# A change to a kernel

A Trainium2 kernel in raw Bass. Each change is traced through the code before it is run; then its result is given, and at the end why.

## The inputs

From the reference program:

~~~python
kernel_name = 'mk_adaln_ffn_d2_seqx_r4_f29fa9'
~~~

The reference program's inputs, by name, type and shape:

~~~text
x: float32 [8, 256, 1024]
condB_thresholds: float32 [8]
condB_deltas: float32 [8]
condB_zeropoints: float32 [8]
itok_B_0_2: int32 [8]
L0_ffn_router_w: float32 [4, 1024]
L0_ffn_A: float32 [4, 16, 1024]
L0_ffn_B: float32 [4, 1024, 16]
L1_cond_W: float32 [1024, 1024]
L1_cond_lora_A: float32 [5, 1024, 32]
L1_cond_lora_B_w: float32 [1024, 32]
L1_ffn_gate: float32 [8, 16]
L1_ffn_kernel: float32 [1024, 1024]
L1_ffn_bias: float32 [1024]
L1_ffn_lora_A: float32 [16, 32, 1024]
L1_ffn_lora_B: float32 [16, 1024, 32]
L1_ffn_lora_A_shared: float32 [32, 1024]
L1_ffn_lora_B_shared: float32 [1024, 32]
~~~

## The kernel

This version passes the check below. Parts that the changes do not touch are left out, as marked.

~~~python
import numpy as np
import concourse.bass as bass
from concourse import mybir
F32 = mybir.dt.float32
F32R = mybir.dt.float32r
I16 = mybir.dt.int16
I32 = mybir.dt.int32
U8 = mybir.dt.uint8
ALU = mybir.AluOpType
ACT = mybir.ActivationFunctionType
AX = mybir.AxisListType.X
P = 128
BATCH = 8
TOK = 256
TT = TOK // P
D = 1024
KT = D // P
G = 8
E, R0 = 4, 16
ER = E * R0
RT = ER + E
R = 32
NL = 16
RG = P // NL
NG = R // RG
LAB = 5
HALF = D // 2
HALVES = 2
STEPS = HALVES * KT
BG = P // R
LEVELS = 63.0
TOP_K = 2.0
LORA0 = 4.0
LORA1 = 0.5
def build(nc, a, out_t, itok):
    arena = [(nc.sbuf_base + 31) // 32 * 32]
    def place(name, shape, dt, at=None, after=0):
# ... lines 38 to 44 left out
    p_hi, _ = place("p_hi", [P, HALVES, KT, HALF], F32R)
# ... lines 46 to 48 left out
    val, _ = place("val", [P, 3, KT, TOK], F32)
    absx, _ = place("absx", [P, KT, TOK], F32)
    level, _ = place("level", [P, 2, KT, TOK], I16)
    inside, _ = place("inside", [P, 2, KT, TOK], U8)
    xq, _ = place("xq", [P, 2, KT, TOK], F32)
# ... lines 54 to 56 left out
    ub, ub_at = place("ub", [P, 2, KT, 2 * R], F32)
    tb, tb_at = place("tb", [P, 2, D], F32)
    uall, _ = place("uall", [P, BATCH, KT, R], F32)
    ra, _ = place("ra", [P, KT, RT], F32)
    bet, _ = place("bet", [P, KT, 2 * ER], F32)
    mg, _ = place("mg", [P, TT, 2 * ER], F32)
    zt, zt_at = place("zt", [P, 2, TOK], F32)
    bu, _ = place("bu", [P, 2, 2 * R], F32)
    ident, _ = place("ident", [P, P], F32R)
    bias, _ = place("bias", [P, KT], F32)
    par, _ = place("par", [P, 3, G], F32)
    thr, _ = place("thr", [P, G], F32)
    inv, _ = place("inv", [P, G], F32)
    shift, _ = place("shift", [P, G], F32)
    unshift, _ = place("unshift", [P, G], F32)
    width, _ = place("width", [P, G], F32)
    before, _ = place("before", [P, TT, E, E], F32)
    lg, _ = place("lg", [P, TT, E], F32)
    beats, _ = place("beats", [P, TT, E, E], F32)
    ties, _ = place("ties", [P, TT, E, E], F32)
    rank, _ = place("rank", [P, TT, E], F32)
    best, _ = place("best", [P, TT], F32)
    gap, _ = place("gap", [P, TT, E], F32)
    expo, _ = place("expo", [P, TT, E], F32)
    gates, _ = place("gates", [P, TT, E], F32)
    total, _ = place("total", [P, TT], F32)
    itok_sb, _ = place("itok_sb", [1, BATCH], I32)
    gate_rep, _ = place("gate_rep", [P, BATCH], F32)
    gsel, _ = place("gsel", [P, RG], F32)
    gmix, _ = place("gmix", [P, BATCH, RG], F32)
    la, _ = place("la", [P, NG, D], F32, p_hi_at)
    lb, _ = place("lb", [P, NG, D], F32, p_lo_at)
    kst, _ = place("kst", [P, KT, HALF], F32, p_hi_at, half_bytes)
    aefft, _ = place("aefft", [P, KT, BATCH * R], F32, p_lo_at, half_bytes)
    alt, _ = place("alt", [P, BATCH // BG, D], F32, p_lo_at, half_bytes + KT * BATCH * R * 4)
    kp_hi, _ = place("kp_hi", [P, KT, HALF], F32R, x_hi_at)
    kp_lo, _ = place("kp_lo", [P, KT, HALF], F32R, x_lo_at)
    w_bytes = KT * P * 4
    w_hi = [place(f"w_hi{i}", [P, KT, P], F32R, xbuf_at, 2 * i * w_bytes)[0] for i in range(2)]
    w_lo = [place(f"w_lo{i}", [P, KT, P], F32R, xbuf_at, (2 * i + 1) * w_bytes)[0] for i in range(2)]
    wst, _ = place("wst", [P, KT, P], F32, ub_at)
    ident_raw, _ = place("ident_raw", [P, P], F32, zt_at)
    tst, _ = place("tst", [P, 2, D], F32, tb_at)
    bw, _ = place("bw", [P, KT, P], F32)
    cbd, _ = place("cbd", [P, BATCH // BG, P], F32, zt_at, TOK * 4)
    bdmask, _ = place("bdmask", [P, P], F32, zt_at, P * 4)
    bet_hi, _ = place("bet_hi", [P, KT, 2 * ER], F32R, xbuf_at, KT * TOK * 4)
    bet_lo, _ = place("bet_lo", [P, KT, 2 * ER], F32R, xbuf_at, KT * TOK * 4 + KT * 2 * ER * 4)
    assert arena[0] <= nc.sbuf_usable_end, (arena[0], nc.sbuf_usable_end)
    t_dram = nc.dram_tensor("t_dram", (BATCH, 2 * R, D), F32).ap()
    bank = [nc.alloc_psum_tensor(f"bank{i}", [P, HALF], F32)[:] for i in range(8)]
    obank, sbank = bank[0:4], bank[4:6]
    zbank, midbank = bank[6], bank[7]
    misc, cbank = zbank, midbank
    mgbank = midbank[:, HALF // 2:HALF]
    sem = nc.alloc_semaphore
    consts_in, lora_in, lb_in, shared_in, bw_in, itok_in, alt_in, ra_in = (
        sem(n) for n in ("consts_in", "lora_in", "lb_in", "shared_in", "bw_in", "itok_in", "alt_in", "ra_in"))
    xq_in = [sem("xq_in0"), sem("xq_in1")]
    k_in, w_in = sem("k_in"), sem("w_in")
    xbuf_in = [sem("xbuf_in0"), sem("xbuf_in1")]
    ub_in = [sem("ub_in0"), sem("ub_in1")]
    tb_in = [sem("tb_in0"), sem("tb_in1")]
    t_stored, v_stored = [sem("t_stored0"), sem("t_stored1")], sem("v_stored")
    out_stored = [sem("out_stored0"), sem("out_stored1")]
    ident_made = sem("ident_made")
    tables, table_step, gmix_made = sem("tables"), sem("table_step"), sem("gmix_made")
    afull, afree, tfull = sem("afull"), sem("afree"), sem("tfull")
    cfull, cbd_made = sem("cfull"), sem("cbd_made")
    vfull, v_made = sem("vfull"), sem("v_made")
    t_made = sem("t_made")
    kfull, k_sum, kp_hi_made, kp_lo_made = sem("kfull"), sem("k_sum"), sem("kp_hi_made"), sem("kp_lo_made")
    w_hi_made, w_lo_made = sem("w_hi_made"), sem("w_lo_made")
    ufull, u_made = sem("ufull"), sem("u_made")
    ofull, p_hi_made, ofree = sem("ofull"), sem("p_hi_made"), sem("ofree")
# ... lines 132 to 135 left out
    mg_made, mgt_full, mgt_made = sem("mg_made"), sem("mgt_full"), sem("mgt_made")
# ... lines 137 to 140 left out
    zfull, zt_made = sem("zfull"), sem("zt_made")
    XPARTS = 2
    XK = KT // XPARTS
    RING = len(obank)
    N_CONST = 7
    AHEAD = 5
    TAKEN = [2, 1, 2, 1, 2, 1, 2, 1, 1, 1, 1, 1, 1, 1, 0, 1] + [0 if i % 5 == 4 else 1 for i in range(50)]
    ORDER = [(c, g) for c in range(BATCH) for g in range(G)]
    SLOTS = STEPS + BATCH * KT
    TAKEN += [0] * (SLOTS - len(TAKEN))
    assert AHEAD + sum(TAKEN) == len(ORDER)
    starts = [AHEAD + sum(TAKEN[:i]) for i in range(SLOTS + 1)]
    GROUPS = [ORDER[starts[i]:starts[i + 1]] for i in range(SLOTS)] + [[]]
    DONE = [max(i for i in range(SLOTS) if (c, G - 1) in GROUPS[i]) for c in range(BATCH)]
    MID = {d + 1: c for c, d in enumerate(DONE)}
    GATE = {d + 2: c for c, d in enumerate(DONE)}
    TURN = {d + 3: c for c, d in enumerate(DONE)}
    OUT = {d + 4 if c < 2 else max(d + 4, STEPS + (c - 1) * KT): c for c, d in enumerate(DONE)}
    XAT, ZAT, ZEND = (3, 5), 5, KT - 1
    def slot(b, j):
        return STEPS + b * KT + j
    def acc(c):
# ... lines 163 to 167 left out
    w_v = a["w"].rearrange("(o p) (i c) -> i p o c", p=P, c=P)
    k_v = a["k"].rearrange("(o p) (h c) -> h p o c", p=P, c=HALF)
    with nc.allow_non_contiguous_dma(reason="rows of 1 KB and small constants"), nc.Block() as block:
# ... lines 171 to 176 left out
                pool.dma_start(xq[:, c % 2], x_v[:, :, c * TOK:(c + 1) * TOK]).then_inc(xq_in[c % 2], 16)
        @block.sync
        def _(sp):
            for dst, name in ((par, "par"), (gate_rep, "gate_rep"), (gsel, "gsel"), (bdmask, "bdmask"), (ident_raw, "ident"),
                              (before, "before"), (bias, "bias")):
                sp.dma_start(dst, a[name]).then_inc(consts_in, 16)
            sp.dma_start(tst[2 * R:3 * R, 0], a["as"]).then_inc(shared_in, 16)
            sp.dma_start(tst[2 * R:3 * R, 1], a["bst"]).then_inc(shared_in, 16)
            sp.dma_start(kst, k_v[0]).then_inc(k_in, 16)
            sp.dma_start(la, a["la"]).then_inc(lora_in, 16)
            sp.dma_start(itok_sb, itok).then_inc(itok_in, 16)
            sp.dma_start(bw, a["bw"]).then_inc(bw_in, 16)
            sp.dma_start(wst, w_v[0]).then_inc(w_in, 16)
            sp.dma_start(lb, a["lb"]).then_inc(lb_in, 16)
            sp.dma_start(ra, a["ra"]).then_inc(ra_in, 16)
            sp.dma_start(bet, a["bet"]).then_inc(ra_in, 16)
            sp.wait_ge(itok_in, 16)
            label = [sp.value_load(itok_sb[0:1, b:b + 1], min_val=0, max_val=LAB - 1) for b in range(BATCH)]
            for b in range(BATCH):
                sp.dma_start(alt[b % BG * R:(b % BG + 1) * R, b // BG],
                             a["alt"][bass.ds(label[b], 1)].rearrange("o r i -> (o r) i")).then_inc(alt_in, 16)
            for g in range(NG):
                sp.wait_ge(t_made, 2 * (g + 1))
                for b in range(BATCH):
                    sp.dma_start(t_dram[b, g * RG:(g + 1) * RG], tst[b * RG:(b + 1) * RG, g % 2]).then_inc(t_stored[g % 2], 16)
            def adapters(b):
                s = b % 2
                sp.dma_start(ub[:, s, :, 0:R], uall[:, b]).then_inc(ub_in[s], 16)
                sp.dma_start(ub[:, s, :, R:2 * R], a["al"][bass.ds(label[b], 1)].rearrange("o p k r -> p (o k) r")).then_inc(ub_in[s], 16)
            def rows(b):
                sp.dma_start(tb[0:2 * R, b % 2], t_dram[b]).then_inc(tb_in[b % 2], 16)
            for n in range(1, STEPS):
                sp.wait_ge(w_hi_made, n)
                sp.wait_ge(w_lo_made, n)
                sp.wait_ge(ufull, min(n, KT))
                sp.dma_start(wst, w_v[n % KT]).then_inc(w_in, 16)
                if n == 1:
                    sp.wait_ge(kp_hi_made, KT)
                    sp.wait_ge(kp_lo_made, KT)
                    sp.wait_ge(vfull, 1)
                    sp.dma_start(kst, k_v[1]).then_inc(k_in, 16)
                if n == KT + 1:
                    sp.wait_ge(v_made, HALVES)
                    for b in range(BATCH):
                        sp.dma_start(t_dram[b, R:2 * R], tst[3 * R:4 * R, 0]).then_inc(v_stored, 16)
                if n == KT + 2:
                    for s in range(2):
                        sp.wait_ge(t_stored[s], 16 * BATCH * NG // 2)
                    sp.wait_ge(v_stored, 16 * BATCH)
                    for b in range(2):
                        rows(b)
            sp.wait_ge(w_hi_made, STEPS)
            sp.wait_ge(w_lo_made, STEPS)
            sp.wait_ge(u_made, KT)
            for b in range(2):
                adapters(b)
            sp.wait_ge(ofull, STEPS - 1)
            sp.dma_start(xbuf[:, 0], x_v[:, :, 0:TOK]).then_inc(xbuf_in[0], 16)
            sp.wait_ge(bpfull, HALVES)
# ... lines 236 to 252 left out
        def _(act):
# ... lines 254 to 275 left out
            def quant(c, g):
                if c == 0 and g == 0:
                    levels(0, 0)
                    magnitude(0)
                if g + 1 < G:
                    levels(c, g + 1)
                elif c + 1 < BATCH:
                    levels(c + 1, 0)
                raise_levels(c, g)
                if c and g == 0:
                    magnitude(c)
            def weight_hi(n):
                act.wait_ge(w_in, 16 * (n + 1))
                if n >= 2:
                    act.wait_ge(ofull, n - 1)
                nc.scalar.activation(w_hi[n % 2], wst, ACT.Copy).then_inc(w_hi_made, 1)
            def kp_split(h):
                for o in range(KT):
                    act.wait_ge(k_sum, h * KT + o + 1)
# ... lines 295 to 303 left out
                nc.scalar.activation(expo, gap, ACT.Exp).then_inc(exp_made, 1)
            def gated_out(c):
                act.wait_ge(mgt_full, c + 1)
                if c >= 2:
                    act.wait_ge(ofull, STEPS + (c - 1) * KT)
                nc.scalar.activation(zt[2 * R:P, c % 2], mgbank[ER:2 * ER, 0:TOK], ACT.Copy).then_inc(mgt_made, 1)
            def gated_steps(k):
                if k in OUT:
                    gated_out(OUT[k])
# ... lines 313 to 324 left out
            def bp_out(s):
                for h in range(HALVES):
                    act.wait_ge(bpfull, h + 1)
                    act.wait_ge(v_stored, 16 * BATCH)
                    nc.scalar.activation(tb[2 * R:P, s, h * HALF:(h + 1) * HALF], sbank[h][ER:2 * ER], ACT.Copy).then_inc(bp_made, 1)
            def rows_out(n):
                g, h = divmod(n, HALVES)
                act.wait_ge(tfull, n + 1)
                if g >= 2 and h == 0:
                    act.wait_ge(t_stored[g % 2], 16 * BATCH * (g // 2))
                nc.scalar.activation(tst[0:2 * R, g % 2, h * HALF:(h + 1) * HALF], obank[n % RING][0:2 * R],
                                     ACT.Copy).then_inc(t_made, 1)
            act.wait_ge(tables, 1)
            nc.scalar.activation(ident, ident_raw, ACT.Copy).then_inc(ident_made, 1)
            quant(*ORDER[0])
            kp_split(0)
            weight_hi(0)
            quant(*ORDER[1])
            for m in range(KT // 2):
                act.wait_ge(afull, m + 1)
                for i in range(2):
                    last = nc.scalar.activation(
                        aefft[:, 2 * m + i].rearrange("p (b g r) -> p b g r", b=BATCH, g=NG),
                        obank[m][:, i * BATCH * R:(i + 1) * BATCH * R].rearrange("p (g b r) -> p b g r", g=NG, b=BATCH), ACT.Copy)
                last.then_inc(afree, 1)
            quant(*ORDER[2])
            for n in range(NG * HALVES):
                rows_out(n)
                if n == NG:
                    quant(*ORDER[3])
            quant(*ORDER[4])
            v_rows(0)
            for c, g in GROUPS[0]:
                quant(c, g)
            for n in range(STEPS):
# ... lines 360 to 368 left out
                gated_steps(n)
                act.wait_ge(ofull, n + 1)
                if n == STEPS - 1:
                    nc.scalar.activation(bet_hi, bet, ACT.Copy).then_inc(bet_hi_made, 1)
                nc.scalar.activation(p_hi[:, h, i], obank[n % RING], ACT.Copy).then_inc(p_hi_made, 1)
                if n == KT - 1:
                    kp_split(1)
                    v_rows(1)
            bu_out(0)
            for p in range(XPARTS):
                x_part(0, p)
            bp_out(0)
            TAKES = [[], [0], [1], [2], [3], [4], [5], [6, 7]]
            for b in range(BATCH):
                for j in range(KT):
                    if j == 0:
                        act.wait_ge(zfull, b + 1)
                        if b >= 2:
                            act.wait_ge(ofull, STEPS + (b - 1) * KT)
                        nc.scalar.activation(zt[0:2 * R, b % 2], zbank[0:2 * R, 0:TOK], ACT.Copy).then_inc(zt_made, 1)
                    if b == 0 and j == 1:
                        bp_out(1)
                    for c, g in GROUPS[slot(b, j) + 1]:
                        quant(c, g)
                    for m in TAKES[j]:
                        act.wait_ge(ofull, STEPS + b * KT + m + 1)
                        nc.scalar.activation(xbuf[:, b % 2, m], obank[m % RING][:, 0:TOK], ACT.Identity,
                                             bias=bias[:, m:m + 1]).then_inc(ofree, 1)
# ... lines 397 to 402 left out
        def _(dve):
# ... lines 404 to 424 left out
                                               ALU.is_gt, ALU.mult).then_inc(q_made, 1)
            def quant(c, g):
                value(c, g)
                if g + 1 < G:
                    mask(c, g + 1)
                if g:
                    merge(c, g)
                if g + 1 == G:
                    finish(c)
            def weight_lo(n):
                dve.wait_ge(w_hi_made, n + 1)
                if n >= 2:
                    dve.wait_ge(ofull, n - 1)
                nc.vector.tensor_tensor(w_lo[n % 2], wst, w_hi[n % 2].bitcast(F32), ALU.subtract).then_inc(w_lo_made, 1)
            def k_add(h):
                for o in range(KT):
                    dve.wait_ge(kfull, h * KT + o + 1)
                    nc.vector.tensor_tensor(kst[:, o], sbank[o % 2], kst[:, o], ALU.add).then_inc(k_sum, 1)
            def kp_lo_part(h):
                for o in range(KT):
                    dve.wait_ge(kp_hi_made, h * KT + o + 1)
                    nc.vector.tensor_tensor(kp_lo[:, o], kst[:, o], kp_hi[:, o].bitcast(F32), ALU.subtract).then_inc(kp_lo_made, 1)
            dve.wait_ge(consts_in, 16 * N_CONST)
            nc.vector.tensor_tensor(gmix, gate_rep.unsqueeze(2).to_broadcast([P, BATCH, RG]),
                                    gsel.unsqueeze(1).to_broadcast([P, BATCH, RG]), ALU.mult).then_inc(gmix_made, 1)
            nc.vector.max(thr, par[:, 0])
            nc.vector.reciprocal(inv, par[:, 1])
            nc.vector.tensor_scalar(width, par[:, 1], LEVELS, None, ALU.mult)
            nc.vector.tensor_tensor(shift, par[:, 1], par[:, 2], ALU.mult).then_inc(table_step, 1)
            dve.wait_ge(table_step, 1)
            nc.vector.tensor_scalar(unshift, shift, -1.0, None, ALU.mult).then_inc(tables, 1)
            nc.vector.memset(mg[:, :, 0:ER], 0.0).then_inc(mg_zeroed, 1)
            GATE_STEPS = 10
            def gate(c):
                done = [0]
# ... lines 460 to 487 left out
                nc.vector.tensor_tensor(x_lo[:, c % 2, part], xbuf[:, c % 2, part], x_hi[:, c % 2, part].bitcast(F32),
                                        ALU.subtract).then_inc(x_lo_made, 1)
            quant(*ORDER[0])
            dve.wait_ge(k_in, 16)
            k_add(0)
            kp_lo_part(0)
            weight_lo(0)
            quant(*ORDER[1])
            quant(*ORDER[2])
            dve.wait_ge(cfull, 1)
            for q in range(BATCH // BG):
                last = nc.vector.scalar_tensor_tensor(cbd[:, q], cbank[:, q * P:(q + 1) * P], LORA1, bdmask, ALU.mult, ALU.mult)
            last.then_inc(cbd_made, 1)
            quant(*ORDER[3])
            quant(*ORDER[4])
            for n in range(STEPS):
                h, i = divmod(n, KT)
                if n == KT - 1:
                    dve.wait_ge(k_in, 32)
                    k_add(1)
                for c, g in GROUPS[n]:
                    quant(c, g)
                if n in GATE:
# ... lines 511 to 515 left out
                    nc.vector.tensor_tensor(bet_lo, bet, bet_hi.bitcast(F32), ALU.subtract).then_inc(bet_lo_made, 1)
                dve.wait_ge(p_hi_made, n + 1)
                nc.vector.tensor_tensor(p_lo[:, h, i], obank[n % RING], p_hi[:, h, i].bitcast(F32), ALU.subtract).then_inc(ofree, 1)
                if n == KT - 1:
                    weight_lo(KT)
                    kp_lo_part(1)
            for p in range(XPARTS):
                x_part(0, p)
            for b in range(BATCH):
# ... lines 525 to 531 left out
        @block.tensor
        def _(pe):
            mm = nc.tensor.matmul
            gm = gmix.rearrange("p b r -> p (b r)")
            pe.wait_ge(gmix_made, 1)
            def k_update(h):
                for o in range(KT):
                    if o >= 2:
                        pe.wait_ge(k_sum, h * KT + o - 1)
                    elif h:
                        pe.wait_ge(u_made, KT - 1 + o)
                    mm(sbank[o % 2], tst[2 * R:3 * R, 0, o * P:(o + 1) * P], tst[2 * R:3 * R, 1, h * HALF:(h + 1) * HALF],
                       start=True, stop=True).then_inc(kfull, 1)
            def v_product(h):
                pe.wait_ge(k_sum, (h + 1) * KT)
                if h == 0:
# ... lines 548 to 552 left out
                last.then_inc(vfull, 1)
            pe.wait_ge(shared_in, 32)
            pe.wait_ge(k_in, 16)
            k_update(0)
            pe.wait_ge(lora_in, 16)
            for o in range(KT):
                at = o % 2 * BATCH * R
# ... lines 560 to 573 left out
                if n >= RING:
                    pe.wait_ge(t_made, n - RING + 1)
                mm(obank[n % RING][0:2 * R], gm, lb[:, g, h * HALF:(h + 1) * HALF], start=True, stop=True).then_inc(tfull, 1)
            pe.wait_ge(ra_in, 32)
            def mid(c):
                pe.wait_ge(q_made, c + 1)
                if c:
                    pe.wait_ge(mgt_made, c)
                for t in range(TT):
                    for k in range(KT):
# ... lines 584 to 593 left out
            def z_begin(c):
                t = c % 2
                pe.wait_ge(ub_in[t], 32 * (c // 2 + 1))
                pe.wait_ge(ra_in, 32)
                if c:
                    pe.wait_ge(zt_made, c)
                    pe.wait_ge(bu_made, c)
# ... lines 601 to 606 left out
            def z_end(c):
                pe.wait_ge(bu_made, c + 1)
                pe.wait_ge(mgt_made, c + 1)
                mm(zbank[0:2 * R, 0:TOK], bu[2 * R:P, c % 2], zt[2 * R:P, c % 2], start=False, stop=True).then_inc(zfull, 1)
            pe.wait_ge(ident_made, 1)
            pe.wait_ge(alt_in, 16 * BATCH)
            pe.wait_ge(cbd_made, 1)
            for n in range(STEPS):
                h, i = divmod(n, KT)
                if n in MID:
                    mid(MID[n])
                if h == 0:
                    pe.wait_ge(w_in, 16 * (n + 1))
                    if i < 2:
                        pe.wait_ge(k_sum, KT - 1 + i)
                    else:
                        pe.wait_ge(u_made, i - 1)
                    for o in range(KT):
                        mm(sbank[i % 2][:, 0:BATCH * R], wst[:, o], aefft[:, o], start=o == 0, stop=False)
                    for q in range(BATCH // BG):
                        last = mm(sbank[i % 2][:, q * P:(q + 1) * P], alt[:, q, i * P:(i + 1) * P], cbd[:, q],
                                  start=False, stop=q == BATCH // BG - 1)
                    last.then_inc(ufull, 1)
                if n == KT - 1:
                    k_update(1)
                pe.wait_ge(w_lo_made, n + 1)
                if n < RING:
                    pe.wait_ge(t_made, NG * HALVES - RING + 1 + n)
# ... lines 635 to 642 left out
                        mm(obank[n % RING][:, i * P % HALF:i * P % HALF + P], ident, ident, start=False, stop=False)
                    last = mm(obank[n % RING], w_lo[n % 2][:, o], kp_hi[:, o], start=False, stop=o == KT - 1)
                last.then_inc(ofull, 1)
                if n == KT - 1:
                    v_product(1)
                if n in TURN:
                    gated_turn(TURN[n])
            z_begin(0)
            pe.wait_ge(bet_lo_made, 1)
# ... lines 652 to 660 left out
            for b in range(BATCH):
                s = b % 2
                pe.wait_ge(x_lo_made, (b + 1) * XPARTS)
                for j in range(KT):
                    if slot(b, j) in MID:
                        mid(MID[slot(b, j)])
                    h, at = j // (KT // 2), j % (KT // 2) * P
                    pe.wait_ge(ofree, STEPS + b * KT + j - RING + 1)
                    o = obank[j % RING][:, 0:TOK]
                    for k in range(KT):
                        mm(o, p_hi[:, h, k, at:at + P], x_hi[:, s, k], start=k == 0, stop=False)
                        mm(o, p_hi[:, h, k, at:at + P], x_lo[:, s, k], start=False, stop=False)
                        mm(o, p_lo[:, h, k, at:at + P], x_hi[:, s, k], start=False, stop=False)
                    if j == 0:
                        pe.wait_ge(zt_made, b + 1)
                        pe.wait_ge(tb_in[s], 16 * (b // 2 + 1))
                        pe.wait_ge(bp_made, HALVES * min(b + 1, 2))
                    mm(o, tb[:, s, j * P:(j + 1) * P], zt[:, s], start=False, stop=True).then_inc(ofull, 1)
                    if slot(b, j) in TURN:
                        gated_turn(TURN[slot(b, j)])
                    if b + 1 < BATCH and j == ZAT:
                        z_begin(b + 1)
                    if b + 1 < BATCH and j == ZEND:
                        z_end(b + 1)
def kernel(**inputs):
    import concourse.bacc as bacc
    from concourse.bass_utils import run_bass_kernel_spmd
# ... lines 688 to 690 left out
    before = np.broadcast_to((i4[None, :] < i4[:, None]).astype(np.float32), (P, TT, E, E))
    arrays = {
# ... lines 693 to 695 left out
        "bet": c(np.tile(v["L0_ffn_B"].reshape(E, KT, P, R0).transpose(2, 1, 0, 3).reshape(P, KT, ER), (1, 1, 2))),
# ... lines 697 to 702 left out
        "gate_rep": c(np.tile(v["L1_ffn_gate"].T, (RG, 1))),
        "bw": c(np.tile(v["L1_cond_lora_B_w"].reshape(KT, P, R).transpose(1, 0, 2), (1, 1, BG))),
# ... lines 705 to 714 left out
    aps = {k: nc.dram_tensor(f"{k}_in", x.shape, mybir.dt.from_np(x.dtype), kind="ExternalInput").ap() for k, x in arrays.items()}
    out_t = nc.dram_tensor("out_t", (D, BATCH * TOK), F32, kind="ExternalOutput").ap()
# ... lines 717 to 721 left out
~~~

## The check

Each version is built for the chip and then run in the instruction-level simulator with its race detector on. The run must end, and the outputs must be finite and agree with the reference within bounds. A version can fail by a data race, a semaphore race, a deadlock, NaN or inf, wrong values, a read of memory that it has not written, or a refusal by the build. The simulator fills memory that was never written with NaN and refuses most reads of bytes that still belong to an earlier tile. The race detector takes semaphore waits and drains, with what follows from them, as order. Queue order serves between TensorE's matmuls and transposes, except in the row-tile case below; on another engine it does not order a compute instruction's write after an earlier compute instruction's read, whatever the distance. It also counts as data races, when nothing orders them, two engines on one PSUM bank and 32-partition quadrant, reads included; two matmuls from different row tiles of one tiling mode into one bank and quadrant; and two Pool instructions in which different Q7 cores both read or both write the same 16 partitions, the cores being counted from each operand's start partition. A wait on an engine's compute instruction covers its earlier compute instructions. Most reads of SBUF or PSUM bytes last written under another tensor's name are refused, padding included.

## Change 1, to the kernel above

~~~diff
--- before.py
+++ after.py
@@ -58,7 +58,7 @@
     tb, tb_at = place("tb", [P, 2, D], F32)
     uall, _ = place("uall", [P, BATCH, KT, R], F32)
     ra, _ = place("ra", [P, KT, RT], F32)
-    bet, _ = place("bet", [P, KT, 2 * ER], F32)
+    bet, bet_at = place("bet", [P, KT, 2 * ER], F32)
     mg, _ = place("mg", [P, TT, 2 * ER], F32)
     zt, zt_at = place("zt", [P, 2, TOK], F32)
     bu, _ = place("bu", [P, 2, 2 * R], F32)
@@ -83,7 +83,7 @@
     itok_sb, _ = place("itok_sb", [1, BATCH], I32)
     gate_rep, _ = place("gate_rep", [P, BATCH], F32)
     gsel, _ = place("gsel", [P, RG], F32)
-    gmix, _ = place("gmix", [P, BATCH, RG], F32)
+    gmix, _ = place("gmix", [P, RG, BATCH], F32)
     la, _ = place("la", [P, NG, D], F32, p_hi_at)
     lb, _ = place("lb", [P, NG, D], F32, p_lo_at)
     kst, _ = place("kst", [P, KT, HALF], F32, p_hi_at, half_bytes)
@@ -94,7 +94,7 @@
     w_bytes = KT * P * 4
     w_hi = [place(f"w_hi{i}", [P, KT, P], F32R, xbuf_at, 2 * i * w_bytes)[0] for i in range(2)]
     w_lo = [place(f"w_lo{i}", [P, KT, P], F32R, xbuf_at, (2 * i + 1) * w_bytes)[0] for i in range(2)]
-    wst, _ = place("wst", [P, KT, P], F32, ub_at)
+    wst = [place(f"wst{i}", [P, KT, P], F32, at)[0] for i, at in enumerate((ub_at, bet_at))]
     ident_raw, _ = place("ident_raw", [P, P], F32, zt_at)
     tst, _ = place("tst", [P, 2, D], F32, tb_at)
     bw, _ = place("bw", [P, KT, P], F32)
@@ -103,7 +103,7 @@
     bet_hi, _ = place("bet_hi", [P, KT, 2 * ER], F32R, xbuf_at, KT * TOK * 4)
     bet_lo, _ = place("bet_lo", [P, KT, 2 * ER], F32R, xbuf_at, KT * TOK * 4 + KT * 2 * ER * 4)
     assert arena[0] <= nc.sbuf_usable_end, (arena[0], nc.sbuf_usable_end)
-    t_dram = nc.dram_tensor("t_dram", (BATCH, 2 * R, D), F32).ap()
+    t_dram = nc.dram_tensor("t_dram", (R, BATCH, D), F32).ap()
     bank = [nc.alloc_psum_tensor(f"bank{i}", [P, HALF], F32)[:] for i in range(8)]
     obank, sbank = bank[0:4], bank[4:6]
     zbank, midbank = bank[6], bank[7]
@@ -113,11 +113,12 @@
     consts_in, lora_in, lb_in, shared_in, bw_in, itok_in, alt_in, ra_in = (
         sem(n) for n in ("consts_in", "lora_in", "lb_in", "shared_in", "bw_in", "itok_in", "alt_in", "ra_in"))
     xq_in = [sem("xq_in0"), sem("xq_in1")]
-    k_in, w_in = sem("k_in"), sem("w_in")
+    k_in, w_in, bet_in = sem("k_in"), [sem("w_in0"), sem("w_in1")], sem("bet_in")
+    par_in = sem("par_in")
     xbuf_in = [sem("xbuf_in0"), sem("xbuf_in1")]
     ub_in = [sem("ub_in0"), sem("ub_in1")]
     tb_in = [sem("tb_in0"), sem("tb_in1")]
-    t_stored, v_stored = [sem("t_stored0"), sem("t_stored1")], sem("v_stored")
+    t_stored, v_moved = [sem("t_stored0"), sem("t_stored1")], sem("v_moved")
     out_stored = [sem("out_stored0"), sem("out_stored1")]
     ident_made = sem("ident_made")
     tables, table_step, gmix_made = sem("tables"), sem("table_step"), sem("gmix_made")
@@ -142,21 +143,24 @@
     XPARTS = 2
     XK = KT // XPARTS
     RING = len(obank)
-    N_CONST = 7
-    AHEAD = 5
-    TAKEN = [2, 1, 2, 1, 2, 1, 2, 1, 1, 1, 1, 1, 1, 1, 0, 1] + [0 if i % 5 == 4 else 1 for i in range(50)]
+    N_CONST = 6
+    AHEAD = 10
+    TAKEN = [2, 1, 2, 2, 1, 2, 2, 1, 2, 1, 0, 1, 1, 1, 0, 1, 2]
     ORDER = [(c, g) for c in range(BATCH) for g in range(G)]
     SLOTS = STEPS + BATCH * KT
+    LAST = STEPS + (BATCH - 1) * KT - 2
+    rest, room = len(ORDER) - AHEAD - sum(TAKEN), LAST + 1 - len(TAKEN)
+    TAKEN += [(i + 1) * rest // room - i * rest // room for i in range(room)]
     TAKEN += [0] * (SLOTS - len(TAKEN))
-    assert AHEAD + sum(TAKEN) == len(ORDER)
     starts = [AHEAD + sum(TAKEN[:i]) for i in range(SLOTS + 1)]
     GROUPS = [ORDER[starts[i]:starts[i + 1]] for i in range(SLOTS)] + [[]]
-    DONE = [max(i for i in range(SLOTS) if (c, G - 1) in GROUPS[i]) for c in range(BATCH)]
+    DONE = [max([-1] + [i for i in range(SLOTS) if (c, G - 1) in GROUPS[i]]) for c in range(BATCH)]
     MID = {d + 1: c for c, d in enumerate(DONE)}
     GATE = {d + 2: c for c, d in enumerate(DONE)}
     TURN = {d + 3: c for c, d in enumerate(DONE)}
     OUT = {d + 4 if c < 2 else max(d + 4, STEPS + (c - 1) * KT): c for c, d in enumerate(DONE)}
-    XAT, ZAT, ZEND = (3, 5), 5, KT - 1
+    XAT, ZAT = (3, 5), 5
+    CLOSE = [0] * (BATCH - 1) + [3]
     def slot(b, j):
         return STEPS + b * KT + j
     def acc(c):
@@ -177,59 +181,60 @@
                 pool.dma_start(xq[:, c % 2], x_v[:, :, c * TOK:(c + 1) * TOK]).then_inc(xq_in[c % 2], 16)
         @block.sync
         def _(sp):
-            for dst, name in ((par, "par"), (gate_rep, "gate_rep"), (gsel, "gsel"), (bdmask, "bdmask"), (ident_raw, "ident"),
+            sp.dma_start(par, a["par"]).then_inc(par_in, 16)
+            sp.dma_start(tst[2 * R:3 * R, 0], a["as"]).then_inc(shared_in, 16)
+            sp.dma_start(tst[2 * R:3 * R, 1], a["bst"]).then_inc(shared_in, 16)
+            for dst, name in ((gate_rep, "gate_rep"), (gsel, "gsel"), (bdmask, "bdmask"), (ident_raw, "ident"),
                               (before, "before"), (bias, "bias")):
                 sp.dma_start(dst, a[name]).then_inc(consts_in, 16)
-            sp.dma_start(tst[2 * R:3 * R, 0], a["as"]).then_inc(shared_in, 16)
-            sp.dma_start(tst[2 * R:3 * R, 1], a["bst"]).then_inc(shared_in, 16)
             sp.dma_start(kst, k_v[0]).then_inc(k_in, 16)
             sp.dma_start(la, a["la"]).then_inc(lora_in, 16)
             sp.dma_start(itok_sb, itok).then_inc(itok_in, 16)
             sp.dma_start(bw, a["bw"]).then_inc(bw_in, 16)
-            sp.dma_start(wst, w_v[0]).then_inc(w_in, 16)
+            sp.dma_start(wst[0], w_v[0]).then_inc(w_in[0], 16)
+            sp.dma_start(ra, a["ra"]).then_inc(ra_in, 16)
             sp.dma_start(lb, a["lb"]).then_inc(lb_in, 16)
-            sp.dma_start(ra, a["ra"]).then_inc(ra_in, 16)
-            sp.dma_start(bet, a["bet"]).then_inc(ra_in, 16)
             sp.wait_ge(itok_in, 16)
             label = [sp.value_load(itok_sb[0:1, b:b + 1], min_val=0, max_val=LAB - 1) for b in range(BATCH)]
             for b in range(BATCH):
                 sp.dma_start(alt[b % BG * R:(b % BG + 1) * R, b // BG],
                              a["alt"][bass.ds(label[b], 1)].rearrange("o r i -> (o r) i")).then_inc(alt_in, 16)
+            sp.dma_start(wst[1], w_v[1]).then_inc(w_in[1], 16)
+            sp.wait_ge(kp_hi_made, KT)
+            sp.wait_ge(kp_lo_made, KT)
+            sp.wait_ge(vfull, 1)
+            sp.dma_start(kst, k_v[1]).then_inc(k_in, 16)
             for g in range(NG):
                 sp.wait_ge(t_made, 2 * (g + 1))
-                for b in range(BATCH):
-                    sp.dma_start(t_dram[b, g * RG:(g + 1) * RG], tst[b * RG:(b + 1) * RG, g % 2]).then_inc(t_stored[g % 2], 16)
+                sp.dma_start(t_dram[g * RG:(g + 1) * RG].rearrange("r b d -> (r b) d"), tst[0:2 * R, g % 2]).then_inc(t_stored[g % 2], 16)
             def adapters(b):
                 s = b % 2
                 sp.dma_start(ub[:, s, :, 0:R], uall[:, b]).then_inc(ub_in[s], 16)
                 sp.dma_start(ub[:, s, :, R:2 * R], a["al"][bass.ds(label[b], 1)].rearrange("o p k r -> p (o k) r")).then_inc(ub_in[s], 16)
             def rows(b):
-                sp.dma_start(tb[0:2 * R, b % 2], t_dram[b]).then_inc(tb_in[b % 2], 16)
-            for n in range(1, STEPS):
-                sp.wait_ge(w_hi_made, n)
-                sp.wait_ge(w_lo_made, n)
-                sp.wait_ge(ufull, min(n, KT))
-                sp.dma_start(wst, w_v[n % KT]).then_inc(w_in, 16)
-                if n == 1:
-                    sp.wait_ge(kp_hi_made, KT)
-                    sp.wait_ge(kp_lo_made, KT)
-                    sp.wait_ge(vfull, 1)
-                    sp.dma_start(kst, k_v[1]).then_inc(k_in, 16)
-                if n == KT + 1:
-                    sp.wait_ge(v_made, HALVES)
-                    for b in range(BATCH):
-                        sp.dma_start(t_dram[b, R:2 * R], tst[3 * R:4 * R, 0]).then_inc(v_stored, 16)
+                sp.dma_start(tb[0:R, b % 2], t_dram[:, b]).then_inc(tb_in[b % 2], 16)
+            for n in range(2, STEPS):
+                sp.wait_ge(w_hi_made, n - 1)
+                sp.wait_ge(w_lo_made, n - 1)
+                sp.wait_ge(ufull, min(n - 1, KT))
+                sp.dma_start(wst[n % 2], w_v[n % KT]).then_inc(w_in[n % 2], 16)
                 if n == KT + 2:
                     for s in range(2):
-                        sp.wait_ge(t_stored[s], 16 * BATCH * NG // 2)
-                    sp.wait_ge(v_stored, 16 * BATCH)
-                    for b in range(2):
-                        rows(b)
+                        sp.wait_ge(t_stored[s], 16 * NG // 2)
+                    sp.wait_ge(kfull, HALVES * KT)
+                    sp.wait_ge(v_made, HALVES)
+                    for s in range(2):
+                        sp.dma_start(tb[R:2 * R, s], tst[3 * R:4 * R, 0]).then_inc(v_moved, 16)
+                        rows(s)
+            sp.wait_ge(u_made, KT)
+            for b in range(2):
+                if b == 0:
+                    sp.wait_ge(w_hi_made, STEPS - 1)
+                    sp.wait_ge(w_lo_made, STEPS - 1)
+                adapters(b)
             sp.wait_ge(w_hi_made, STEPS)
             sp.wait_ge(w_lo_made, STEPS)
-            sp.wait_ge(u_made, KT)
-            for b in range(2):
-                adapters(b)
+            sp.dma_start(bet, a["bet"]).then_inc(bet_in, 16)
             sp.wait_ge(ofull, STEPS - 1)
             sp.dma_start(xbuf[:, 0], x_v[:, :, 0:TOK]).then_inc(xbuf_in[0], 16)
             sp.wait_ge(bpfull, HALVES)
@@ -277,18 +282,18 @@
                 if c == 0 and g == 0:
                     levels(0, 0)
                     magnitude(0)
+                if c and g == 1:
+                    magnitude(c)
                 if g + 1 < G:
                     levels(c, g + 1)
                 elif c + 1 < BATCH:
                     levels(c + 1, 0)
                 raise_levels(c, g)
-                if c and g == 0:
-                    magnitude(c)
             def weight_hi(n):
-                act.wait_ge(w_in, 16 * (n + 1))
+                act.wait_ge(w_in[n % 2], 16 * (n // 2 + 1))
                 if n >= 2:
                     act.wait_ge(ofull, n - 1)
-                nc.scalar.activation(w_hi[n % 2], wst, ACT.Copy).then_inc(w_hi_made, 1)
+                nc.scalar.activation(w_hi[n % 2], wst[n % 2], ACT.Copy).then_inc(w_hi_made, 1)
             def kp_split(h):
                 for o in range(KT):
                     act.wait_ge(k_sum, h * KT + o + 1)
@@ -325,34 +330,37 @@
             def bp_out(s):
                 for h in range(HALVES):
                     act.wait_ge(bpfull, h + 1)
-                    act.wait_ge(v_stored, 16 * BATCH)
+                    act.wait_ge(v_moved, 32)
                     nc.scalar.activation(tb[2 * R:P, s, h * HALF:(h + 1) * HALF], sbank[h][ER:2 * ER], ACT.Copy).then_inc(bp_made, 1)
             def rows_out(n):
                 g, h = divmod(n, HALVES)
                 act.wait_ge(tfull, n + 1)
                 if g >= 2 and h == 0:
-                    act.wait_ge(t_stored[g % 2], 16 * BATCH * (g // 2))
+                    act.wait_ge(t_stored[g % 2], 16 * (g // 2))
                 nc.scalar.activation(tst[0:2 * R, g % 2, h * HALF:(h + 1) * HALF], obank[n % RING][0:2 * R],
                                      ACT.Copy).then_inc(t_made, 1)
             act.wait_ge(tables, 1)
-            nc.scalar.activation(ident, ident_raw, ACT.Copy).then_inc(ident_made, 1)
             quant(*ORDER[0])
+            quant(*ORDER[1])
             kp_split(0)
             weight_hi(0)
-            quant(*ORDER[1])
+            act.wait_ge(consts_in, 16 * N_CONST)
+            nc.scalar.activation(ident, ident_raw, ACT.Copy).then_inc(ident_made, 1)
+            quant(*ORDER[2])
             for m in range(KT // 2):
                 act.wait_ge(afull, m + 1)
                 for i in range(2):
                     last = nc.scalar.activation(
                         aefft[:, 2 * m + i].rearrange("p (b g r) -> p b g r", b=BATCH, g=NG),
-                        obank[m][:, i * BATCH * R:(i + 1) * BATCH * R].rearrange("p (g b r) -> p b g r", g=NG, b=BATCH), ACT.Copy)
+                        obank[m][:, i * BATCH * R:(i + 1) * BATCH * R].rearrange("p (g r b) -> p b g r", g=NG, b=BATCH), ACT.Copy)
                 last.then_inc(afree, 1)
-            quant(*ORDER[2])
+                if m % 2:
+                    quant(*ORDER[3 + m // 2])
+            quant(*ORDER[5])
             for n in range(NG * HALVES):
                 rows_out(n)
-                if n == NG:
-                    quant(*ORDER[3])
-            quant(*ORDER[4])
+                if n % 2:
+                    quant(*ORDER[6 + n // 2])
             v_rows(0)
             for c, g in GROUPS[0]:
                 quant(c, g)
@@ -369,6 +377,7 @@
                 gated_steps(n)
                 act.wait_ge(ofull, n + 1)
                 if n == STEPS - 1:
+                    act.wait_ge(bet_in, 16)
                     nc.scalar.activation(bet_hi, bet, ACT.Copy).then_inc(bet_hi_made, 1)
                 nc.scalar.activation(p_hi[:, h, i], obank[n % RING], ACT.Copy).then_inc(p_hi_made, 1)
                 if n == KT - 1:
@@ -378,10 +387,13 @@
             for p in range(XPARTS):
                 x_part(0, p)
             bp_out(0)
-            TAKES = [[], [0], [1], [2], [3], [4], [5], [6, 7]]
+            def takes(b, j):
+                closed = [[], list(range(CLOSE[b] + 1))] + [[m] for m in range(CLOSE[b] + 1, KT)]
+                closed = [[]] * CLOSE[b] + closed
+                return closed[j] if j + 1 < KT else closed[KT - 1] + closed[KT]
             for b in range(BATCH):
                 for j in range(KT):
-                    if j == 0:
+                    if j == CLOSE[b]:
                         act.wait_ge(zfull, b + 1)
                         if b >= 2:
                             act.wait_ge(ofull, STEPS + (b - 1) * KT)
@@ -390,7 +402,7 @@
                         bp_out(1)
                     for c, g in GROUPS[slot(b, j) + 1]:
                         quant(c, g)
-                    for m in TAKES[j]:
+                    for m in takes(b, j):
                         act.wait_ge(ofull, STEPS + b * KT + m + 1)
                         nc.scalar.activation(xbuf[:, b % 2, m], obank[m % RING][:, 0:TOK], ACT.Identity,
                                              bias=bias[:, m:m + 1]).then_inc(ofree, 1)
@@ -425,7 +437,9 @@
                                                ALU.is_gt, ALU.mult).then_inc(q_made, 1)
             def quant(c, g):
                 value(c, g)
-                if g + 1 < G:
+                if g == 1:
+                    mask(c, 1)
+                if g and g + 1 < G:
                     mask(c, g + 1)
                 if g:
                     merge(c, g)
@@ -435,24 +449,26 @@
                 dve.wait_ge(w_hi_made, n + 1)
                 if n >= 2:
                     dve.wait_ge(ofull, n - 1)
-                nc.vector.tensor_tensor(w_lo[n % 2], wst, w_hi[n % 2].bitcast(F32), ALU.subtract).then_inc(w_lo_made, 1)
-            def k_add(h):
-                for o in range(KT):
-                    dve.wait_ge(kfull, h * KT + o + 1)
-                    nc.vector.tensor_tensor(kst[:, o], sbank[o % 2], kst[:, o], ALU.add).then_inc(k_sum, 1)
+                nc.vector.tensor_tensor(w_lo[n % 2], wst[n % 2], w_hi[n % 2].bitcast(F32), ALU.subtract).then_inc(w_lo_made, 1)
+            def k_add(h, o):
+                dve.wait_ge(k_in, 16 * (h + 1))
+                dve.wait_ge(kfull, h * KT + o + 1)
+                update = zbank if h else sbank[o % 2]
+                nc.vector.tensor_tensor(kst[:, o], update, kst[:, o], ALU.add).then_inc(k_sum, 1)
             def kp_lo_part(h):
                 for o in range(KT):
                     dve.wait_ge(kp_hi_made, h * KT + o + 1)
                     nc.vector.tensor_tensor(kp_lo[:, o], kst[:, o], kp_hi[:, o].bitcast(F32), ALU.subtract).then_inc(kp_lo_made, 1)
-            dve.wait_ge(consts_in, 16 * N_CONST)
-            nc.vector.tensor_tensor(gmix, gate_rep.unsqueeze(2).to_broadcast([P, BATCH, RG]),
-                                    gsel.unsqueeze(1).to_broadcast([P, BATCH, RG]), ALU.mult).then_inc(gmix_made, 1)
+            dve.wait_ge(par_in, 16)
             nc.vector.max(thr, par[:, 0])
             nc.vector.reciprocal(inv, par[:, 1])
             nc.vector.tensor_scalar(width, par[:, 1], LEVELS, None, ALU.mult)
             nc.vector.tensor_tensor(shift, par[:, 1], par[:, 2], ALU.mult).then_inc(table_step, 1)
             dve.wait_ge(table_step, 1)
             nc.vector.tensor_scalar(unshift, shift, -1.0, None, ALU.mult).then_inc(tables, 1)
+            dve.wait_ge(consts_in, 16 * N_CONST)
+            nc.vector.tensor_tensor(gmix, gate_rep.unsqueeze(1).to_broadcast([P, RG, BATCH]),
+                                    gsel.unsqueeze(2).to_broadcast([P, RG, BATCH]), ALU.mult).then_inc(gmix_made, 1)
             nc.vector.memset(mg[:, :, 0:ER], 0.0).then_inc(mg_zeroed, 1)
             GATE_STEPS = 10
             def gate(c):
@@ -488,23 +504,21 @@
                 nc.vector.tensor_tensor(x_lo[:, c % 2, part], xbuf[:, c % 2, part], x_hi[:, c % 2, part].bitcast(F32),
                                         ALU.subtract).then_inc(x_lo_made, 1)
             quant(*ORDER[0])
-            dve.wait_ge(k_in, 16)
-            k_add(0)
+            quant(*ORDER[1])
+            for o in range(KT):
+                k_add(0, o)
             kp_lo_part(0)
             weight_lo(0)
-            quant(*ORDER[1])
-            quant(*ORDER[2])
+            for i in range(2, 6):
+                quant(*ORDER[i])
             dve.wait_ge(cfull, 1)
             for q in range(BATCH // BG):
                 last = nc.vector.scalar_tensor_tensor(cbd[:, q], cbank[:, q * P:(q + 1) * P], LORA1, bdmask, ALU.mult, ALU.mult)
             last.then_inc(cbd_made, 1)
-            quant(*ORDER[3])
-            quant(*ORDER[4])
+            for i in range(6, AHEAD):
+                quant(*ORDER[i])
             for n in range(STEPS):
                 h, i = divmod(n, KT)
-                if n == KT - 1:
-                    dve.wait_ge(k_in, 32)
-                    k_add(1)
                 for c, g in GROUPS[n]:
                     quant(c, g)
                 if n in GATE:
@@ -516,9 +530,11 @@
                     nc.vector.tensor_tensor(bet_lo, bet, bet_hi.bitcast(F32), ALU.subtract).then_inc(bet_lo_made, 1)
                 dve.wait_ge(p_hi_made, n + 1)
                 nc.vector.tensor_tensor(p_lo[:, h, i], obank[n % RING], p_hi[:, h, i].bitcast(F32), ALU.subtract).then_inc(ofree, 1)
+                if h == 0:
+                    k_add(1, i)
                 if n == KT - 1:
+                    kp_lo_part(1)
                     weight_lo(KT)
-                    kp_lo_part(1)
             for p in range(XPARTS):
                 x_part(0, p)
             for b in range(BATCH):
@@ -532,16 +548,17 @@
         @block.tensor
         def _(pe):
             mm = nc.tensor.matmul
-            gm = gmix.rearrange("p b r -> p (b r)")
+            gm = gmix.rearrange("p r b -> p (r b)")
             pe.wait_ge(gmix_made, 1)
-            def k_update(h):
-                for o in range(KT):
-                    if o >= 2:
-                        pe.wait_ge(k_sum, h * KT + o - 1)
-                    elif h:
-                        pe.wait_ge(u_made, KT - 1 + o)
-                    mm(sbank[o % 2], tst[2 * R:3 * R, 0, o * P:(o + 1) * P], tst[2 * R:3 * R, 1, h * HALF:(h + 1) * HALF],
-                       start=True, stop=True).then_inc(kfull, 1)
+            def k_update(h, o):
+                if h:
+                    pe.wait_ge(k_in, 32)
+                    pe.wait_ge(v_made, 1)
+                    pe.wait_ge(k_sum, KT + o)
+                elif o >= 2:
+                    pe.wait_ge(k_sum, o - 1)
+                mm(zbank if h else sbank[o % 2], tst[2 * R:3 * R, 0, o * P:(o + 1) * P], tst[2 * R:3 * R, 1, h * HALF:(h + 1) * HALF],
+                   start=True, stop=True).then_inc(kfull, 1)
             def v_product(h):
                 pe.wait_ge(k_sum, (h + 1) * KT)
                 if h == 0:
@@ -553,7 +570,8 @@
                 last.then_inc(vfull, 1)
             pe.wait_ge(shared_in, 32)
             pe.wait_ge(k_in, 16)
-            k_update(0)
+            for o in range(KT):
+                k_update(0, o)
             pe.wait_ge(lora_in, 16)
             for o in range(KT):
                 at = o % 2 * BATCH * R
@@ -574,9 +592,9 @@
                 if n >= RING:
                     pe.wait_ge(t_made, n - RING + 1)
                 mm(obank[n % RING][0:2 * R], gm, lb[:, g, h * HALF:(h + 1) * HALF], start=True, stop=True).then_inc(tfull, 1)
-            pe.wait_ge(ra_in, 32)
             def mid(c):
                 pe.wait_ge(q_made, c + 1)
+                pe.wait_ge(ra_in, 16)
                 if c:
                     pe.wait_ge(mgt_made, c)
                 for t in range(TT):
@@ -594,7 +612,7 @@
             def z_begin(c):
                 t = c % 2
                 pe.wait_ge(ub_in[t], 32 * (c // 2 + 1))
-                pe.wait_ge(ra_in, 32)
+                pe.wait_ge(bet_in, 16)
                 if c:
                     pe.wait_ge(zt_made, c)
                     pe.wait_ge(bu_made, c)
@@ -613,22 +631,18 @@
             pe.wait_ge(cbd_made, 1)
             for n in range(STEPS):
                 h, i = divmod(n, KT)
-                if n in MID:
-                    mid(MID[n])
                 if h == 0:
-                    pe.wait_ge(w_in, 16 * (n + 1))
+                    pe.wait_ge(w_in[n % 2], 16 * (n // 2 + 1))
                     if i < 2:
                         pe.wait_ge(k_sum, KT - 1 + i)
                     else:
                         pe.wait_ge(u_made, i - 1)
                     for o in range(KT):
-                        mm(sbank[i % 2][:, 0:BATCH * R], wst[:, o], aefft[:, o], start=o == 0, stop=False)
+                        mm(sbank[i % 2][:, 0:BATCH * R], wst[n % 2][:, o], aefft[:, o], start=o == 0, stop=False)
                     for q in range(BATCH // BG):
                         last = mm(sbank[i % 2][:, q * P:(q + 1) * P], alt[:, q, i * P:(i + 1) * P], cbd[:, q],
                                   start=False, stop=q == BATCH // BG - 1)
                     last.then_inc(ufull, 1)
-                if n == KT - 1:
-                    k_update(1)
                 pe.wait_ge(w_lo_made, n + 1)
                 if n < RING:
                     pe.wait_ge(t_made, NG * HALVES - RING + 1 + n)
@@ -643,8 +657,12 @@
                         mm(obank[n % RING][:, i * P % HALF:i * P % HALF + P], ident, ident, start=False, stop=False)
                     last = mm(obank[n % RING], w_lo[n % 2][:, o], kp_hi[:, o], start=False, stop=o == KT - 1)
                 last.then_inc(ofull, 1)
+                if h == 0:
+                    k_update(1, i)
                 if n == KT - 1:
                     v_product(1)
+                if n in MID:
+                    mid(MID[n])
                 if n in TURN:
                     gated_turn(TURN[n])
             z_begin(0)
@@ -662,8 +680,6 @@
                 s = b % 2
                 pe.wait_ge(x_lo_made, (b + 1) * XPARTS)
                 for j in range(KT):
-                    if slot(b, j) in MID:
-                        mid(MID[slot(b, j)])
                     h, at = j // (KT // 2), j % (KT // 2) * P
                     pe.wait_ge(ofree, STEPS + b * KT + j - RING + 1)
                     o = obank[j % RING][:, 0:TOK]
@@ -671,17 +687,21 @@
                         mm(o, p_hi[:, h, k, at:at + P], x_hi[:, s, k], start=k == 0, stop=False)
                         mm(o, p_hi[:, h, k, at:at + P], x_lo[:, s, k], start=False, stop=False)
                         mm(o, p_lo[:, h, k, at:at + P], x_hi[:, s, k], start=False, stop=False)
-                    if j == 0:
+                    if j == CLOSE[b]:
+                        if b:
+                            z_end(b)
                         pe.wait_ge(zt_made, b + 1)
                         pe.wait_ge(tb_in[s], 16 * (b // 2 + 1))
+                        pe.wait_ge(v_moved, 32)
                         pe.wait_ge(bp_made, HALVES * min(b + 1, 2))
-                    mm(o, tb[:, s, j * P:(j + 1) * P], zt[:, s], start=False, stop=True).then_inc(ofull, 1)
+                    for m in range(CLOSE[b] + 1) if j == CLOSE[b] else [j] if j > CLOSE[b] else []:
+                        mm(obank[m % RING][:, 0:TOK], tb[:, s, m * P:(m + 1) * P], zt[:, s], start=False, stop=True).then_inc(ofull, 1)
+                    if slot(b, j) in MID:
+                        mid(MID[slot(b, j)])
                     if slot(b, j) in TURN:
                         gated_turn(TURN[slot(b, j)])
                     if b + 1 < BATCH and j == ZAT:
                         z_begin(b + 1)
-                    if b + 1 < BATCH and j == ZEND:
-                        z_end(b + 1)
 def kernel(**inputs):
     import concourse.bacc as bacc
     from concourse.bass_utils import run_bass_kernel_spmd
~~~

### Trace

1. Hunks in order.
 - `bet_at` is kept. `gmix` becomes [P, RG, BATCH]. `wst` becomes two tensors, at `ub_at` and `bet_at`. `t_dram` becomes (R, BATCH, D).
 - Semaphores: `w_in` is a pair, `bet_in` and `par_in` are new, and `v_moved` replaces `v_stored`.
 - Schedule: N_CONST 6, AHEAD 10, a new TAKEN with a computed tail, DONE with a -1 floor, and `CLOSE` in place of `ZEND`.
 - SP queue: new load order, one store per `g`, v rows copied inside SBUF, `kst` half 1 loaded early, `bet` loaded late.
 - ACT: `magnitude(c)` moves to g == 1, `ident` comes later, the quant order changes, and `takes(b, j)` replaces TAKES.
 - DVE: `mask(c, 1)` moves to quant(c, 1). `k_add(h, o)` reads `zbank` for half 1. `par_in` is waited first.
 - PE: `k_update(1, i)` runs once per step into `zbank`. `mid` moves to the end of a slot. `z_end(b)` moves to j == CLOSE[b], with a loop that closes the groups.

2. Do the aliases fit? `wst[i]` takes 8*128*4 = 4096 bytes. `bet` is 8*128*4 = 4096 and `ub` is 2*8*64*4 = 4096. Slot 1 is read by steps n = 1, 3, ..., 15. `bet` is loaded after `w_hi_made` and `w_lo_made` reach 16, and `ufull` 8 was waited at n = 9. The loads into `ub` follow counts of 15, which cover n = 14. Readers of `bet` wait on `bet_in` or on `bet_hi_made` behind it. No byte is taken early.

3. Does `w_in` count right? Step n waits `16 * (n // 2 + 1)` on `w_in[n % 2]`: n = 0 and n = 1 wait 16, n = 14 and n = 15 wait 128. Each has received n // 2 + 1 loads by then. A load for n is issued only after n - 2 was split (`w_hi_made, n - 1` and `w_lo_made, n - 1`), so two loads never share one of the semaphores in flight.

4. Does the (r, b) layout hold? `gm` column r*8+b puts row r*8+b of `tst` at (r, b). The store goes to `t_dram[g*8:(g+1)*8]` as "(r b) d", which is the same order. `rows(b)` reads `t_dram[:, b]`, 32 rows, into `tb[0:R]`. The `aefft` copy now reads "(g r b)" and writes "p b g r". Both sides agree.

5. Are the v rows moved safely? `tb[R:2R, s]` lies on stored `tst` rows. SP first waits both `t_stored` at 16*4//2 = 32, which is two stores of 16 each. It also waits `v_made` 2 and `kfull` 16. `bp_out` overwrites partitions 64 to 127 only after `v_moved` 32, the full count of both copies. PE waits `v_moved` 32 as well, so this closes.

6. Does `zbank` serve both `k_update(1, o)` and its reader? The update for o waits `k_sum, KT + o`, so for o = 1 it needs 9, which is `k_add(1, 0)`. For o = 7 it needs 15. `v_made` 1 comes before the first. No PSUM overlap follows from the printed lines. The bodies of `v_product` and `v_rows` are left out.

7. Can SP's early wait on `vfull` 1 block the stores of t? `v_product(0)` is issued in unprinted lines. No printed call for it stands after the t matmuls, so a place before them is consistent, but the loop's opening is also left out. This stays unsettled and decides nothing below.

8. Are the ACT and DVE quant orders matched? ACT runs 0, 1, then 2, then 3 and 4 after m = 1 and m = 3, then 5, then 6 to 9 at n = 1, 3, 5, 7. DVE runs 0, 1, k_add, 2 to 5, cbd, 6 to 9. Both consume ten, as AHEAD says. The semaphores inside the helpers are left out.

9. The schedule tables, by hand. Running sums of TAKEN over the 17 fixed entries are 2, 3, 5, 7, 8, 10, 12, 13, 15, 16, 16, 17, 18, 19, 19, 20, 22. Adding AHEAD = 10 gives the end index of each slot.
 - c = 0 ends at index 7, inside AHEAD, so DONE = -1, MID 0, TURN 2, OUT 3.
 - c = 1 ends at index 15, slot 3 (15, 16), so MID 4, TURN 6, OUT 7.
 - c = 2 ends at index 23, slot 8 (23, 24), so MID 9, TURN 11, OUT max(12, 24) = 24.
 - c = 3 ends at index 31, slot 16 (30, 31), so DONE = 16, MID 17, OUT max(20, 32) = 32.
 - c = 7 ends at index 63. LAST = 70, rest = 32, room = 54, and the final entry is 32 - 31 = 1. DONE = 70, MID 71, TURN 73, OUT 74.

10. `gated_out(1)` now runs at step 7 and writes `zt[2R:P, 1]`, on the bytes of `cbd`. Does PE still read `cbd` at n = 7? It does, in the u product. An ACT wait on `ufull` 8 before `gated_steps(7)` would order it, but lines 360-368 are left out. This is a possible race, not a shown one.

11. The end of the run: with CLOSE[7] = 3, PE opens banks 0 to 3 and closes all four at j = 3. The `ofree` wait at j = 3 is 16+56+3-4+1 = 72, all of batch 6. `takes(7, 4)` is [0, 1, 2, 3] and `takes(7, 7)` is [6, 7], so all eight are drained. `gated_out(7)` at slot 74 precedes j = 3 at slot 75. This is coherent.

12. Is each `mid(c)` placed where its waits can be met? It carries `if c: pe.wait_ge(mgt_made, c)`, and `mgt_made` rises in `gated_out`.
 - mid(1), end of step 4, needs 1. `gated_out(0)` at OUT 3 needs `mgt_full` 1 from TURN 2. Met.
 - mid(2), end of step 9, needs 2. `gated_out(1)` at OUT 7 needs TURN 6. Met.
 - mid(3), end of slot 17, needs 3, so `gated_out(2)` must have run.

13. `gated_out(2)` has `if c >= 2: act.wait_ge(ofull, STEPS + (c - 1) * KT)`, that is 16 + 8 = 24. Slot 17 is b = 0, j = 1. PE has issued 16 increments of `ofull` in the step loop and two more for j = 0 and j = 1, so `ofull` is 18 at most. PE can issue the 19th only after `mid(3)`. PE waits for `mgt_made` 3, ACT's `gated_out(2)` waits for `ofull` 24, and the cycle is closed.

14. Could the unseen placement of `gated_steps` in the batch loop save it? OUT puts `gated_out(2)` at 24, but even an earlier call stops on the same `ofull` 24, since that wait stands inside `gated_out`. `zt` slot 0 is in use by batch 0, which is why the wait exists. Can another increment of `mgt_made` help? The only printed one is in `gated_out`, and the waits count one per c (`mgt_made, c + 1` in z_end).

15. Was the old placement free of this? Old running indices put 23 in slot 15 and 31 in slot 24, so mid(3) stood at the start of slot 25 and OUT[2] at 24. By then PE had issued `ofull` up to 25, so ACT could pass 24. The count agrees with the version that passes, and the change moves mid(3) eight slots forward, across that bound.

16. Weighing: layouts, aliases, the v copy and the final CLOSE hold. The `cbd` overwrite and the place of `v_product(0)` depend on hidden lines. The cycle at slot 17 rests on printed waits and arithmetic and holds on every schedule. The forecast is a hang with PE in `mid(3)` and ACT stopped waiting for `ofull` that PE cannot produce.

Verdict before the run: it deadlocks (chance of passing: 4 in 100).

### Result

The version deadlocked.

~~~text
DeadlockException: Deadlock detected!
simulate(): machine quiescent with 51 timeline(s) still parked — deadlock:
  core 0 I-127: parked on SemWait { wait: SyncWait { sync_type: semaphore, id: 150, ant_name: Some("levels_made"), wait_mode: sem_ge_imm, wait_value: Some(40), wait_reg: None }, receive_overhead_ns: 8 }
  core 0 I-1707: parked on SemWait { wait: SyncWait { sync_type: semaphore, id: 156, ant_name: Some("mid_made"), wait_mode: sem_ge_imm, wait_value: Some(4), wait_reg: None }, receive_overhead_ns: 7 }
  core 0 I-2978: parked on SemWait { wait: SyncWait { sync_type: semaphore, id: 163, ant_name: Some("mgt_made"), wait_mode: sem_ge_imm, wait_value: Some(3), wait_reg: None }, receive_overhead_ns: 29 }
[cut]
~~~

## Trying a fix

Steps 12 and 13 found it: `mgt_made` 3 is PE's wait in `mid(3)` at slot 17, so `mid_made` 4 never comes, while `gated_out(2)` needs `ofull` 24. `mid(4)` slips likewise: slot 31 precedes `OUT[3]` 32. A repair must delay each `mid(c)` past `OUT[c - 1]`.

~~~diff
--- before.py
+++ after.py
@@ -155,5 +155,6 @@
     starts = [AHEAD + sum(TAKEN[:i]) for i in range(SLOTS + 1)]
     GROUPS = [ORDER[starts[i]:starts[i + 1]] for i in range(SLOTS)] + [[]]
-    DONE = [max([-1] + [i for i in range(SLOTS) if (c, G - 1) in GROUPS[i]]) for c in range(BATCH)]
+    DONE = [max([STEPS + (c - 2) * KT if c > 2 else -1] + [i for i in range(SLOTS) if (c, G - 1) in GROUPS[i]])
+            for c in range(BATCH)]
     MID = {d + 1: c for c, d in enumerate(DONE)}
     GATE = {d + 2: c for c, d in enumerate(DONE)}
~~~

The floor puts `mid(3)` after slot 25 and `mid(4)` after slot 33, behind `OUT[2]` 24 and `OUT[3]` 32. The others keep slots 44, 58 and 71. `TURN` 27 and 35 still precede `OUT` 32 and 40, and every `z_end` finds its gate turned. Quantization keeps its pace, and three `val` slots likely cover the later reads. Hidden waits, or a race over `cbd` that the hang concealed, remain the risk. Chance of passing: 77 in 100.

The patched version deadlocked.

~~~text
DeadlockException: Deadlock detected!
simulate(): machine quiescent with 9 timeline(s) still parked — deadlock:
  Core 0: ACT waits for PE, PE waits for DVE, DVE waits for ACT.
  Core 0: ACT is stuck at I-832 (Activation, kernel.py:280): mid_made (Sem156) is 3 and must be >= 4. PE I-3230 (Matmult, kernel.py:603) would add 1, but comes 71 instructions after I-3153, where PE is stuck; 4 more instructions would add to it.
  Core 0: PE is stuck at I-3153 (EventSemaphore, just before kernel.py:688): x_lo_made (Sem165) is 3 and must be >= 4. DVE I-1726 (TensorTensor, kernel.py:505) would add 1, but comes 4 instructions after I-1718, where DVE is stuck; 12 more instructions would add to it.
[cut]
~~~

### A second try, on top of the first

The first fault is gone, but the patch fell short: it delayed `mid(3)` while quantization of c = 4 kept its pace. The two parked lines show ACT needing `mid_made` 4 and PE needing `x_lo_made` 4, which is batch 1's second `x_part`. PE wants it at slot 24, before `mid(3)` at slot 25. With rest 32 and room 54, (4, 2), index 34, falls in slot 22, so ACT quantizes it at slot 21, where `XAT` likely places that `x_part`. The activation at line 280 is likely in `raise_levels`, whose `val` scratch likely includes c = 3's slot. Both orders must hold: `mid(3)` after `OUT[2]` 24, and (4, 2) after `mid(3)`. `TAKEN` itself can therefore finish c = 3 at slot 24. The floor in `DONE` then becomes needless.

~~~diff
--- before.py
+++ after.py
@@ -146,5 +146,5 @@
     N_CONST = 6
     AHEAD = 10
-    TAKEN = [2, 1, 2, 2, 1, 2, 2, 1, 2, 1, 0, 1, 1, 1, 0, 1, 2]
+    TAKEN = [2, 1, 2, 2, 1, 2, 2, 1, 2, 1, 0, 1, 1, 1, 0, 1, 0, 0, 0, 1, 0, 0, 0, 0, 1]
     ORDER = [(c, g) for c in range(BATCH) for g in range(G)]
     SLOTS = STEPS + BATCH * KT
@@ -155,6 +155,5 @@
     starts = [AHEAD + sum(TAKEN[:i]) for i in range(SLOTS + 1)]
     GROUPS = [ORDER[starts[i]:starts[i + 1]] for i in range(SLOTS)] + [[]]
-    DONE = [max([STEPS + (c - 2) * KT if c > 2 else -1] + [i for i in range(SLOTS) if (c, G - 1) in GROUPS[i]])
-            for c in range(BATCH)]
+    DONE = [max([-1] + [i for i in range(SLOTS) if (c, G - 1) in GROUPS[i]]) for c in range(BATCH)]
     MID = {d + 1: c for c, d in enumerate(DONE)}
     GATE = {d + 2: c for c, d in enumerate(DONE)}
~~~

The fixed entries still sum to 22, so rest stays 32 and room becomes 46. `DONE` for c = 3 to 7 is 24, 36, 47, 59, 70, so the mids run at 25, 37, 48, 60, 71, each after the preceding `OUT` of 24, 32, 40, 51, 63. Index 34 moves to slot 29; indices 42, 50 and 58 fall in slots 40, 52 and 63, behind their mids. A race the hangs concealed is the main remaining risk. Chance of passing: 80 in 100.

The patched version passed the check.

The run confirms that the full patch cures the fault without touching a wait; the patched version was not run on a chip. It gives up the early finish of chunk 3, which ends in slot 24 again, as before the change. `raise_levels`, the `val` scratch and the place of the second `x_part` were guesses at left-out lines. "A repair must delay each `mid(c)`" is too strong: another buffer of `zt` would let `gated_out` wait for a lower count. With two buffers the count must stay, since `gated_out(2)` writes slot 0 of `zt`, which batch 0 reads until `ofull` 24.

## Why change 1 failed

The rule comes from the code: queues that run in order hang when they wait on each other in a circle. Before the change, `mid(3)` stood at the start of slot 25, behind the `OUT` slot of chunk 2.

The second rule comes from the first try's run. Delaying a reader such as `mid(3)` without delaying the quantization that waits for it can close another circle, here through ACT, DVE and PE. That ACT activation waits for `mid(3)`; which buffer makes it wait is not printed.

A chip would hang too (not run); the Trainium skill's page on debugging hangs lists unsatisfiable semaphore waits as a cause.

The trace in hindsight. The forecast was right. Steps 12 and 13 decided it, and step 15's recount holds. Step 14 did not name an earlier point that ACT cannot pass: `takes(0, 3)` is [2] and needs `ofull` 19, while PE stops at 18. The cycle still runs through `mid(3)`.

Steps 7 and 10 rested on left-out lines. The parked `mgt_made` 3 shows that `vfull` 1 was reached, which settles step 7. The patched version still writes chunk 1's gates over `cbd` at step 7 (`OUT` 7, slot 1) and passed, so step 10's suspected race is absent there, though the ordering line is not printed. Step 8's helper semaphores were unseen too, and the first try met one of the waits on `mid_made` that the printed lines do not show.

To carry over. When a schedule change moves work that waits on a double-buffered producer, recount, at the new slot, how many increments the waiting engine has issued against the count that producer needs to reuse its buffer. If the producer needs more than that, the two queues lock. When the cure delays that work, recount also what waits for the work itself.
